# Reworking the tail's second batch norm: statistics taken from PSUM, six results kept in their banks, a new split of work between engines, and separate banks for the final transposes

A Trainium2 kernel in raw Bass, reviewed for correctness before it was run.

## The reference

~~~python
import numpy as np
import jax
import jax.numpy as jnp
def _softmax(x, axis=-1):
    return jax.nn.softmax(x, axis=axis)
def _gelu(x):
    return jax.nn.gelu(x, approximate=True)
def _silu(x):
    return jax.nn.silu(x)
def _sigmoid(x):
    return jax.nn.sigmoid(x)
def _layernorm(x, axis=-1, eps=1e-05):
    m = jnp.mean(x, axis=axis, keepdims=True)
    v = jnp.var(x, axis=axis, keepdims=True)
    return (x - m) / jnp.sqrt(v + eps)
def _scatter_add(tgt, idx, src, axis=0):
    return tgt.at[idx].add(src)
def _segment_sum(src, seg, n):
    return jax.ops.segment_sum(src, seg, n)
kernel_name = 'mk_adj_preln_d2_adj_r2_bd4ff5'
def setup_inputs(seed: int=0):
    np.random.seed(seed)
    _w = jnp.asarray
    def _rec_inputs():
        import jax
        import jax.numpy as jnp
        _gk = jax.random.key(seed)
        x = -0.000125 + 0.9999 * jax.random.normal(jax.random.fold_in(_gk, 1), (16, 512, 128), jnp.float32)
        _a = jax.random.bernoulli(jax.random.fold_in(_gk, 2), 0.015625, (512, 512))
        _a = jnp.logical_or(_a, jnp.swapaxes(_a, -1, -2))
        _a = jnp.logical_or(_a, jnp.eye(512, dtype=bool))
        _af = _a.astype(jnp.float32)
        _af = _af * jax.random.uniform(jax.random.fold_in(_gk, 3), (512, 512), jnp.float32, 0.05, 0.000488281)
        adj = _af
        return (x, adj)
    x, adj = _rec_inputs()
    def _L0_gnn_setup():
        import jax, jax.numpy as jnp
        import numpy as np
        B, T, D, H = (64, 1024, 128, 128)
        MAX_SKIP = 4
        def _lstm_last(Wih, Whh, bih, bhh, xs):
            N, _, Hd = xs.shape
            bias = bih + bhh
            def step(carry, x_t):
                h, c = carry
                g = x_t @ Wih.T + h @ Whh.T + bias
                i, f, gg, o = jnp.split(g, 4, axis=-1)
                c = jax.nn.sigmoid(f) * c + jax.nn.sigmoid(i) * jnp.tanh(gg)
                h = jax.nn.sigmoid(o) * jnp.tanh(c)
                return ((h, c), None)
            init = (jnp.zeros((N, Hd), xs.dtype), jnp.zeros((N, Hd), xs.dtype))
            (h_last, _), _ = jax.lax.scan(step, init, jnp.swapaxes(xs, 0, 1))
            return h_last
        key = jax.random.key(seed)
        ks = jax.random.split(key, 8)
        s = 0.05
        x = jax.random.normal(ks[0], (B, T, D), jnp.float32)
        adj = jax.random.uniform(ks[1], (T, T), jnp.float32) / T
        Wg0 = jax.random.normal(ks[2], (D, H), jnp.float32) * s
        bg0 = jnp.zeros((H,), jnp.float32)
        Wg1 = jax.random.normal(ks[3], (H, H), jnp.float32) * s
        bg1 = jnp.zeros((H,), jnp.float32)
        Wih = jax.random.normal(ks[4], (MAX_SKIP, 4 * H, H), jnp.float32) * s
        Whh = jax.random.normal(ks[5], (MAX_SKIP, 4 * H, H), jnp.float32) * s
        bih = jax.random.normal(ks[6], (MAX_SKIP, 4 * H), jnp.float32) * s
        bhh = jax.random.normal(ks[7], (MAX_SKIP, 4 * H), jnp.float32) * s
        return dict(x=x, adj=adj, Wg0=Wg0, bg0=bg0, Wg1=Wg1, bg1=bg1, Wih=Wih, Whh=Whh, bih=bih, bhh=bhh)
    _L0_gnn_all = _L0_gnn_setup()
    _L0_gnn_in = {k: v for k, v in _L0_gnn_all.items() if k in ('Wg0', 'bg0', 'Wg1', 'bg1', 'Wih', 'Whh', 'bih', 'bhh')}
    del _L0_gnn_all
    def _L1_gnn_setup():
        import jax, jax.numpy as jnp
        import numpy as np
        EPS = 1e-05
        def _batchnorm(x, gamma, beta):
            mu = jnp.mean(x, axis=0)
            var = jnp.var(x, axis=0)
            return (x - mu) * jax.lax.rsqrt(var + EPS) * gamma + beta
        key = jax.random.key(seed)
        ks = jax.random.split(key, 4)
        b, n, d, h, o = (32, 1024, 128, 256, 128)
        features = jax.random.normal(ks[0], (b, n, d), dtype=jnp.float32)
        A = jax.random.uniform(ks[1], (n, n), dtype=jnp.float32)
        lim1 = float(np.sqrt(6.0 / (d + h)))
        W1 = jax.random.uniform(ks[2], (h, d), minval=-lim1, maxval=lim1, dtype=jnp.float32)
        b1 = jnp.zeros((h,), jnp.float32)
        lim2 = float(np.sqrt(6.0 / (h + o)))
        W2 = jax.random.uniform(ks[3], (o, h), minval=-lim2, maxval=lim2, dtype=jnp.float32)
        b2 = jnp.zeros((o,), jnp.float32)
        g1 = jnp.ones((h,), jnp.float32)
        be1 = jnp.zeros((h,), jnp.float32)
        g2 = jnp.ones((o,), jnp.float32)
        be2 = jnp.zeros((o,), jnp.float32)
        return {'features': features, 'A': A, 'W1': W1, 'b1': b1, 'g1': g1, 'be1': be1, 'W2': W2, 'b2': b2, 'g2': g2, 'be2': be2}
    _L1_gnn_all = _L1_gnn_setup()
    _L1_gnn_in = {k: v for k, v in _L1_gnn_all.items() if k in ('W1', 'b1', 'g1', 'be1', 'W2', 'b2', 'g2', 'be2')}
    del _L1_gnn_all
    return {'x': x, 'adj': adj, 'L0_gnn_Wg0': _L0_gnn_in['Wg0'], 'L0_gnn_bg0': _L0_gnn_in['bg0'], 'L0_gnn_Wg1': _L0_gnn_in['Wg1'], 'L0_gnn_bg1': _L0_gnn_in['bg1'], 'L0_gnn_Wih': _L0_gnn_in['Wih'], 'L0_gnn_Whh': _L0_gnn_in['Whh'], 'L0_gnn_bih': _L0_gnn_in['bih'], 'L0_gnn_bhh': _L0_gnn_in['bhh'], 'L1_gnn_W1': _L1_gnn_in['W1'], 'L1_gnn_b1': _L1_gnn_in['b1'], 'L1_gnn_g1': _L1_gnn_in['g1'], 'L1_gnn_be1': _L1_gnn_in['be1'], 'L1_gnn_W2': _L1_gnn_in['W2'], 'L1_gnn_b2': _L1_gnn_in['b2'], 'L1_gnn_g2': _L1_gnn_in['g2'], 'L1_gnn_be2': _L1_gnn_in['be2']}
def reference(x, adj, L0_gnn_Wg0, L0_gnn_bg0, L0_gnn_Wg1, L0_gnn_bg1, L0_gnn_Wih, L0_gnn_Whh, L0_gnn_bih, L0_gnn_bhh, L1_gnn_W1, L1_gnn_b1, L1_gnn_g1, L1_gnn_be1, L1_gnn_W2, L1_gnn_b2, L1_gnn_g2, L1_gnn_be2):
    import jax
    import jax.numpy as jnp
    def _L0_gnn_ref(x, adj, Wg0, bg0, Wg1, bg1, Wih, Whh, bih, bhh):
        import jax, jax.numpy as jnp
        import numpy as np
        B, T, D, H = (64, 1024, 128, 128)
        MAX_SKIP = 4
        def _lstm_last(Wih, Whh, bih, bhh, xs):
            N, _, Hd = xs.shape
            bias = bih + bhh
            def step(carry, x_t):
                h, c = carry
                g = x_t @ Wih.T + h @ Whh.T + bias
                i, f, gg, o = jnp.split(g, 4, axis=-1)
                c = jax.nn.sigmoid(f) * c + jax.nn.sigmoid(i) * jnp.tanh(gg)
                h = jax.nn.sigmoid(o) * jnp.tanh(c)
                return ((h, c), None)
            init = (jnp.zeros((N, Hd), xs.dtype), jnp.zeros((N, Hd), xs.dtype))
            (h_last, _), _ = jax.lax.scan(step, init, jnp.swapaxes(xs, 0, 1))
            return h_last
        h = jax.nn.relu(jnp.einsum('ts,bsh->bth', adj, x @ Wg0 + bg0))
        h = jax.nn.relu(jnp.einsum('ts,bsh->bth', adj, h @ Wg1 + bg1))
        Bv, Tv, Hd = h.shape
        for p in range(1, MAX_SKIP + 1):
            nw = Tv // p
            wins = h[:, :nw * p, :].reshape(Bv * nw, p, Hd)
            last = _lstm_last(Wih[p - 1], Whh[p - 1], bih[p - 1], bhh[p - 1], wins)
            idx = jnp.arange(nw) * p + (p - 1)
            h = h.at[:, idx, :].set(last.reshape(Bv, nw, Hd))
        return h
    def _L1_gnn_ref(features, A, W1, b1, g1, be1, W2, b2, g2, be2):
        import jax, jax.numpy as jnp
        import numpy as np
        EPS = 1e-05
        def _batchnorm(x, gamma, beta):
            mu = jnp.mean(x, axis=0)
            var = jnp.var(x, axis=0)
            return (x - mu) * jax.lax.rsqrt(var + EPS) * gamma + beta
        b, n, d = features.shape
        A_norm = A + jnp.eye(n, dtype=A.dtype)
        deg = jnp.sum(A_norm, axis=0) + jnp.sum(A_norm, axis=1) - jnp.diagonal(A_norm)
        dinv = jax.lax.rsqrt(deg)
        A_hat = A_norm * dinv[:, None] * dinv[None, :]
        agg = jnp.einsum('nm,bmd->bnd', A_hat, features)
        x = agg.reshape(-1, d)
        h = jax.nn.relu(_batchnorm(x @ W1.T + b1, g1, be1))
        out = h @ W2.T + b2
        out = _batchnorm(out, g2, be2)
        return out.reshape(b, n, -1)
    h = jnp.maximum(_layernorm(x, axis=-1), 0.0)
    x = x + _L0_gnn_ref(h, adj, L0_gnn_Wg0, L0_gnn_bg0, L0_gnn_Wg1, L0_gnn_bg1, L0_gnn_Wih, L0_gnn_Whh, L0_gnn_bih, L0_gnn_bhh)
    h = jnp.maximum(_layernorm(x, axis=-1), 0.0)
    x = x + _L1_gnn_ref(h, adj, L1_gnn_W1, L1_gnn_b1, L1_gnn_g1, L1_gnn_be1, L1_gnn_W2, L1_gnn_b2, L1_gnn_g2, L1_gnn_be2)
    return x
_drawn_inputs = setup_inputs
def setup_inputs(seed=0):
    import zlib
    import numpy as np
    out = dict(_drawn_inputs(seed))
    spreads = {'L0_gnn_bg0': (0.0, 0.8),
     'L0_gnn_bg1': (0.0, 0.8),
     'L1_gnn_b1': (0.0, 0.8),
     'L1_gnn_g1': (1.0, 0.2),
     'L1_gnn_be1': (0.0, 0.1),
     'L1_gnn_b2': (0.0, 0.8),
     'L1_gnn_g2': (1.0, 0.2),
     'L1_gnn_be2': (0.0, 0.1)}
    factors = {'L0_gnn_Wg0': 8.0, 'L0_gnn_Wg1': 8.0, 'L0_gnn_Wih': 6.272, 'L0_gnn_Whh': 8.0}
    for name, (base, spread) in spreads.items():
        noise = np.random.default_rng([zlib.crc32(name.encode()), seed]).standard_normal(out[name].shape)
        drawn = base * np.exp(spread * noise) if base else spread * noise
        out[name] = jnp.asarray(drawn.astype(out[name].dtype))
    for name, factor in factors.items():
        out[name] = (out[name] * factor).astype(out[name].dtype)
    return out
~~~

## The kernel before

This version passed the check below.

Parts that the change does not touch are left out, as marked.

~~~python
import concourse.bass as bass
from concourse import mybir
from contextlib import ExitStack
F32 = mybir.dt.float32
F32R = mybir.dt.float32r
ALU = mybir.AluOpType
ACT = mybir.ActivationFunctionType
AX = mybir.AxisListType
EPS = 1e-5
P = 128
CHUNKS = 4
T = CHUNKS * P
BATCHES = 16
PER_ROUND = 4
ROUNDS = BATCHES // PER_ROUND
HALVES = 2
MAX_SKIP = 4
CHAINS = 2
SUBS = PER_ROUND // CHAINS
I_GATE, F_GATE, G_GATE, O_GATE = range(4)
STEPS = [(1, 0, 0, 1), (1, 0, 1, 1)] + [(p, s, 0, 2) for p in range(2, MAX_SKIP + 1) for s in range(p)]
ORDER = ([(chain, s) for chain in range(CHAINS) for s in range(SUBS)]
         + [(chain, s) for s in range(SUBS, len(STEPS)) for chain in range(CHAINS)])
N_SLOTS = ROUNDS * len(ORDER)
TURNS = [(r, chain, *STEPS[s]) for r in range(ROUNDS) for chain, s in ORDER]
N_TURNS = len(TURNS)
def tile_of(g):
    return g % CHAINS
def gates_of(step):
    return (I_GATE, G_GATE, O_GATE) if step == 0 else (F_GATE, I_GATE, G_GATE, O_GATE)
GATES_BEFORE, LATER_BEFORE, FIRST_BEFORE = [0], [0], [0]
for _t in TURNS:
# ... lines 33 to 35 left out
N_GATES = GATES_BEFORE[-1]
STEP_AT, CLASS_AT, LATER_CLASS_AT, PREV, LAST, EVEN_AT, STATES_AT = {}, {}, {}, {}, {}, {}, {}
for _n, (_r, _chain, _p, _step, _sub, _) in enumerate(TURNS):
    PREV[_n] = _n - CHAINS if _n >= CHAINS else None
    LAST[_r, _chain] = _n
    if _p >= 3 and _step + 1 < _p:
# ... lines 42 to 49 left out
    elif _p < MAX_SKIP:
        CLASS_AT[_r, _chain, _p + 1, 0] = len(CLASS_AT) + 1
N_STEPS = len(STEP_AT)
N_CLASSES = len(CLASS_AT)
N_LATER_CLASSES = len(LATER_CLASS_AT)
N_FIRST = FIRST_BEFORE[-1]
GATE_BANKS = 6
SETUP_BANKS = 4
BUSY_FOR_ADJ, BUSY_FOR_BN1, BUSY_FOR_BN2 = 11, 20, 16
LATE = BATCHES - PER_ROUND
SPILLED = BATCHES - 2 * PER_ROUND
END_ORDER = list(range(SPILLED, LATE)) + list(range(SPILLED)) + list(range(LATE, BATCHES))
WHOLE = (0, 4, 8, 12)
SPLIT = tuple(k for k in range(BATCHES) if k not in WHOLE)
DVE_HALVES = ((1, 0), (1, 1))
ACT_HALVES = ()
POOL_HALVES = tuple((k, half) for k in SPLIT for half in range(HALVES) if (k, half) not in DVE_HALVES + ACT_HALVES)
def halves_to(halves, k):
    return sum(j <= k for j, _ in halves)
AGG0, LIN0, LIN1, AGG1 = range(4)
EARLY = PER_ROUND
PRE_POS = {"stats": (-5, 4, 7, 13), "norm": (-2, 6, 10, 16),
           AGG0: (0, 8, 13, 18), LIN0: (1, 10, 14, 19), LIN1: (2, 11, 15, 20), AGG1: (4, 12, 17, 21)}
POST_POS = {"turn": (0, 1, 2, 3), "agg": (6, 9, 14, 19), "hid0": (7, 10, 16, 20), "hid1": (8, 11, 17, 21),
            "norm": (5, 7, 12, 17), "stats": (3, 5, 9, 15)}
IN_PROLOGUE = [(kind, EARLY + b) for kind, spots in PRE_POS.items() for b in range(PER_ROUND) if spots[b] < 0]
PRE_AFTER = [[(kind, n) for kind, spots in PRE_POS.items() for n in range(EARLY, BATCHES)
              if len(ORDER) * (n // PER_ROUND - 1) + spots[n % PER_ROUND] == slot] for slot in range(N_SLOTS)]
LEFT = LATE - 1
POST_AFTER = [[(kind, n) for kind, spots in POST_POS.items() for n in range(LATE)
               if (n < LEFT or kind in ("turn", "stats", "norm")) and len(ORDER) * (n // PER_ROUND + 1) + spots[n % PER_ROUND] == slot] for slot in range(N_SLOTS)]
DINV_DIAG, DINV_ROWS = 2, 4
HAT_CHUNK = (5, 9, 12, 17)
DEG_ROWS, DEG_HI, DEG_LO, DEG_DIAG = range(4)
SPLITS = (AGG0, LIN0, LIN1, AGG1, "turn", "agg")
def makes_parts(slot):
    return slot < N_SLOTS and TURNS[slot][2] >= 3 and TURNS[slot][3] + 1 < TURNS[slot][2]
NORMS_AFTER = [[at for at in (slot - 1, slot) if at >= 0 and makes_parts(at + 1) == (at < slot)] for slot in range(N_SLOTS)]
def batch_of(r, chain, sub):
    return PER_ROUND * r + SUBS * chain + sub
def class_count(r, chain, p):
    return CLASS_AT[(r, chain, 1, SUBS - 1) if p == 2 else (r, chain, p, 0)]
def build(nc, x, adj, Wg0, bg0, Wg1, bg1, Wih, Whh, bih, bhh, W1, b1, g1, be1, W2, b2, g2, be2, out):
    x_rows = x.rearrange("b (p c) d -> b p (c d)", c=CHUNKS)
    out_rows = out.rearrange("b (p c) d -> b p (c d)", c=CHUNKS)
    z_dram = nc.dram_tensor("z_spill", (SPILLED, P, HALVES * T), F32).ap()
    x1_dram = nc.dram_tensor("x1_spill", (LATE, P, T), F32).ap()
    whole = ExitStack()
    main = ExitStack()
    with whole:
        def sb(name, shape, dt=F32, ctx=whole):
            return ctx.enter_context(nc.sbuf_tensor(name, shape, dt))
        def pair(name, shape, ctx=whole):
            return [sb(f"{name}_{part}", shape, F32R, ctx) for part in ("hi", "lo")]
        def sem(name):
            return whole.enter_context(nc.semaphore(name))
# ... lines 106 to 146 left out
        whh = pair("whh", [P, MAX_SKIP - 1, 4, P], main)
        by_class = pair("by_class", [P, CHAINS, T * SUBS], main)
        hstep = pair("hstep", [P, CHAINS, T], main)
        gate = sb("gate", [P, CHAINS, 4, T], F32, main)
        cell = sb("cell", [P, CHAINS, T], F32, main)
        y_last = [y_post[:, :], cell[:, 0, :]]
        main.close()
        z_back = sb("z_back", [P, SPILLED + PER_ROUND, HALVES * T])
        sb("z_pad", [P, HALVES * T])
        x1_back = sb("x1_back", [P, LATE, T])
        hid = [pair(f"hid{i}", [P, HALVES, T]) for i in range(3)]
        bn1 = sb("bn1", [P, 6, HALVES])
        bn2 = sb("bn2", [P, 6, 1])
        adj_raw = x1
        wih_raw = z_ring[:, 0:2, :].rearrange("p a (t d) -> p (a t) d", d=P)
        whh_raw = z_ring[:, 2:4, :].rearrange("p a (t d) -> p (a t) d", d=P)
        h32_flat = h32[:, :, :, :].rearrange("p c t s -> p (c t s)")
        w1_raw = h32_flat[:, 0:HALVES * P].rearrange("p (a d) -> p a d", a=HALVES)
        w2_raw = h32_flat[:, T:T + HALVES * P].rearrange("p (a d) -> p a d", a=HALVES)
        wg_raw = h32_flat[:, 2 * T:2 * T + 2 * P].rearrange("p (a d) -> p a d", a=2)
        hat_t = z_ring[:, 0, 0:T]
        deg_fix = y_post[:, :].rearrange("p (c q) -> p c q", c=CHUNKS)
        gate_ps = [whole.enter_context(nc.psum_tensor(f"gate_ps{i}", [P, T], F32)) for i in range(GATE_BANKS)]
        pre_ps = whole.enter_context(nc.psum_tensor("pre_ps", [P, T], F32))
        post_ps = whole.enter_context(nc.psum_tensor("post_ps", [P, T], F32))
        TURN_PS = {LATE: pre_ps, LATE + 1: post_ps, LATE + 2: gate_ps[1], LATE + 3: gate_ps[2]}
        AGG_PS = {LEFT: gate_ps[0], LATE: gate_ps[5], LATE + 1: pre_ps, LATE + 2: post_ps, LATE + 3: gate_ps[5]}
        HID_PS = {LEFT: (gate_ps[3], gate_ps[4]), LATE: (gate_ps[0], gate_ps[1]), LATE + 1: (gate_ps[2], gate_ps[3]),
                  LATE + 2: (gate_ps[4], pre_ps), LATE + 3: (gate_ps[0], gate_ps[1])}
        def f32(ap):
            return ap.bitcast(F32)
        consts_ready = sem("consts_ready")
        adj_in, small_in, wlin_in, wg_in, bias_in = (
            sem(n) for n in ("adj_in", "small_in", "wlin_in", "wg_in", "bias_in"))
        wih_in = [sem(f"wih_in{p}") for p in range(MAX_SKIP)]
        whh_in = [sem(f"whh_in{p}") for p in range(MAX_SKIP - 1)]
        setup_mm, setup_hi, setup_lo = sem("setup_mm"), sem("setup_hi"), sem("setup_lo")
        rows_hi, rows_ready = sem("rows_hi"), sem("rows_ready")
        wg_hi, wg_ready = sem("wg_hi"), sem("wg_ready")
        diag_part, deg_ready, deg_sum = sem("diag_part"), sem("deg_ready"), sem("deg_sum")
        dinv_ready, dscale_ready, dinv_mm, hat_part, hat_ready = (
            sem("dinv_ready"), sem("dscale_ready"), sem("dinv_mm"), sem("hat_part"), sem("hat_ready"))
# ... lines 189 to 198 left out
        z_out = [sem(f"z_out{i}") for i in range(PER_ROUND)]
        turn_mm, x1_ready = sem("turn_mm"), sem("x1_ready")
        tail_rstd, tail_y = sem("tail_rstd"), sem("tail_y")
        post_stats, post_y, post_nhi, post_nlo = (sem(f"post_{n}") for n in ("stats", "y", "nhi", "nlo"))
        agg_mm, agg_hi, agg_lo = sem("agg_mm"), sem("agg_hi"), sem("agg_lo")
        hid_mm, z_ready, z_stats = sem("hid_mm"), sem("z_ready"), sem("z_stats")
        z_in = [sem(f"z_in{i}") for i in range(SPILLED)]
        x1b_in = sem("x1b_in")
        bn1_mv, bn1_var, bn1_rstd, bn1_scale, bn1_part, bn1_ready = (
            sem(f"bn1_{n}") for n in ("mv", "var", "rstd", "scale", "part", "ready"))
        bn2_mv, bn2_var, bn2_rstd, bn2_scale, bn2_part, bn2_ready = (
            sem(f"bn2_{n}") for n in ("mv", "var", "rstd", "scale", "part", "ready"))
        t_dve, whole_ready, t_pool, hid_hi, hid_lo, out_mm, z2_ready, z2_stats = (
            sem(n) for n in ("t_dve", "whole_ready", "t_pool", "hid_hi", "hid_lo", "out_mm", "z2_ready", "z2_stats"))
        y_act, y_pool, fin_mm, fin_ready, stored = (
            sem(n) for n in ("y_act", "y_pool", "fin_mm", "fin_ready", "stored"))
        BANKS = ([("adj", c) for c in range(CHUNKS)] + [("rowsum", 0), ("vec", 0)]
                 + [("wih", p) for p in range(MAX_SKIP)] + [("whh", p) for p in range(MAX_SKIP - 1)] + [("wlin", 0)])
        BANK_AT = {kind_i: k for k, kind_i in enumerate(BANKS)}
        PROLOGUE = ([("stats", 0), ("bank", 0), ("norm", 0), ("stats", 1), ("bank", 1), ("bank", 2), ("bank", 3),
                     ("norm", 1), ("stats", 2), (AGG0, 0), ("rows", 0), ("bank", 4), ("rows", 1), (AGG0, 1), (LIN0, 0),
                     ("bank", 5), ("norm", 2), ("stats", 3), ("bank", 6), (LIN0, 1), (AGG0, 2), ("norm", 3),
                     ("bank", 7), (LIN1, 0), (LIN1, 1), (LIN0, 2), ("bank", 8), ("deg", DEG_ROWS), (AGG0, 3), ("deg", DEG_HI), (AGG1, 0), ("bank", 9),
                     (LIN0, 3), (LIN1, 2), ("deg", DEG_LO), (AGG1, 1), ("bank", 10)]
                    + [(kind, n) for kind, n in IN_PROLOGUE if kind == "stats"]
# ... lines 224 to 227 left out
        UNITS = [(n, kind) for kind, n in PROLOGUE if kind in (AGG0, LIN0, LIN1, AGG1)]
        def pre_number(n, k):
            return UNITS.index((n, k)) if n < EARLY else 4 * n + k
        SPLIT_UNITS = [unit for unit in UNITS if unit[1] != LIN0]
        def parts_number(n, k):
            return SPLIT_UNITS.index((n, k)) if n < EARLY else 3 * n + (AGG0, LIN1, AGG1).index(k)
        def prologue_ps(n):
            return (pre_ps, post_ps, gate_ps[SETUP_BANKS], gate_ps[SETUP_BANKS + 1])[n]
        def z_new(n):
            return z_ring[:, n % PER_ROUND, :] if n < LATE else z_back[:, n - PER_ROUND, :]
        def z_end(n):
            return z_back[:, n, :] if n < SPILLED else z_new(n)
        def x1_end(n):
            return x1_back[:, n, :] if n < LATE else x1[:, n % PER_ROUND, :]
        def class_of(chain, q, c):
            count = T // q
# ... lines 244 to 254 left out
        def _(pool):
# ... lines 256 to 264 left out
            nc.gpsimd.memset(ones_f[:, :], 1.0).then_inc(consts_ready, 1)
            def norm_scale(n, mv, ln, stats):
                pool.wait_ge(stats, n + 1)
                nc.gpsimd.tensor_tensor(ln[:, 0, :], mv[:, :, 1], eps[:, :], ALU.add)
                nc.gpsimd.tensor_tensor(ln[:, 2, :], mv[:, :, 0], minus_one[:, :], ALU.mult)
                nc.gpsimd.drain()
                return nc.gpsimd.tensor_tensor(ln[:, 1, :], ln[:, 0, :], minus_half[:, :], ALU.pow)
            def layer_norm(n, y, src, mv, ln, stats, ready):
                norm_scale(n, mv, ln, stats)
                nc.gpsimd.drain()
                for c in range(CHUNKS):
                    last = nc.gpsimd.tensor_scalar(y[:, c * P:(c + 1) * P], src[:, c * P:(c + 1) * P],
                                                   ln[:, 2, c:c + 1], ln[:, 1, c:c + 1], ALU.add, ALU.mult)
                last.then_inc(ready, 1)
            def norm_pre(n):
                layer_norm(n, x_pre[:, n % 2, :], x_pre[:, n % 2, :], mv_pre[n % 2], ln_pre[n % 2], pre_stats, pre_y)
# ... lines 281 to 289 left out
            pool.wait_ge(deg_sum, 1)
            nc.gpsimd.tensor_tensor(deg[:, DEG_ROWS, :], deg[:, DEG_ROWS, :], deg[:, DEG_LO, :], ALU.add).then_inc(deg_sum, 1)
            pool.wait_ge(deg_sum, 2)
            nc.gpsimd.tensor_tensor(deg[:, DEG_ROWS, :], deg[:, DEG_ROWS, :], ones_f[:, 0:CHUNKS], ALU.add).then_inc(deg_sum, 1)
            pool.wait_ge(deg_sum, 3)
            nc.gpsimd.tensor_tensor(dinv[:, :], deg[:, DEG_ROWS, :], minus_half[:, :], ALU.pow).then_inc(dinv_ready, 1)
# ... lines 296 to 310 left out
            for n in range(LATE, LATE + 2):
                norm_scale(n, mv_post[n % 2], ln_post[n % 2], post_stats).then_inc(tail_rstd, 1)
            for n in range(LATE + 2, BATCHES):
                norm_post(n, y_last[n % 2])
            def batch_norm(bn, var, rstd):
                nc.gpsimd.tensor_tensor(bn[:, 3, :], bn[:, 2, :], minus_half[:, 0:bn.shape[2]], ALU.pow)\
                    .then_inc(rstd, 1)
            pool.wait_ge(bn1_var, 1)
            batch_norm(bn1, bn1_var, bn1_rstd)
            pool.wait_ge(bn1_ready, 1)
            for k, b in enumerate(END_ORDER):
                if b < SPILLED:
                    pool.wait_ge(z_in[b], 16)
                for half in range(HALVES):
                    if (k, half) in POOL_HALVES:
                        zz = z_end(b)[:, half * T:(half + 1) * T]
                        nc.gpsimd.tensor_scalar(zz, zz, bn1[:, 4, half:half + 1], bn1[:, 5, half:half + 1],
                                                ALU.mult, ALU.add).then_inc(t_pool, 1)
            pool.wait_ge(bn2_var, 1)
            batch_norm(bn2, bn2_var, bn2_rstd)
            pool.wait_ge(bn2_ready, 1)
            for k, b in enumerate(END_ORDER):
                if k % 3 == 2:
                    zz = z_end(b)
                    nc.gpsimd.tensor_scalar(zz[:, T:2 * T], zz[:, 0:T], bn2[:, 4, 0:1], bn2[:, 5, 0:1],
                                            ALU.mult, ALU.add).then_inc(y_pool, 1)
        @block.sync
        def _(sp):
            sp.dma_start(x_pre[:, 0, :], x_rows[0]).then_inc(xpre_in[0], 16)
            sp.dma_start(adj_raw[:, :, :], adj.rearrange("(p c) s -> p c s", c=CHUNKS)).then_inc(adj_in, 16)
            sp.dma_start(x_pre[:, 1, :], x_rows[1]).then_inc(xpre_in[1], 16)
            sp.dma_start(vec_rows[0:16, :], bih.rearrange("p (g h) -> (p g) h", g=4)).then_inc(small_in, 16)
            sp.dma_start(bhh_rows[:, :], bhh.rearrange("p (g h) -> (p g) h", g=4)).then_inc(small_in, 16)
            for row, v in ((V_B1, b1), (V_G1, g1), (V_BE1, be1)):
                sp.dma_start(vec_rows[row:row + 2, :], v.rearrange("(a h) -> a h", a=HALVES)).then_inc(small_in, 16)
            for row, v in ((V_B2, b2), (V_G2, g2), (V_BE2, be2), (V_BE2 + 1, be2)):
                sp.dma_start(vec_rows[row:row + 1, :], v.rearrange("(a h) -> a h", a=1)).then_inc(small_in, 16)
            for p in range(MAX_SKIP):
# ... lines 349 to 369 left out
            for r in range(ROUNDS):
# ... lines 371 to 379 left out
                else:
                    sp.wait_ge(pre_lo, 3 * BATCHES)
                    for b in range(SPILLED):
                        if b < PER_ROUND:
# ... lines 384 to 416 left out
            for k, b in enumerate(END_ORDER):
                sp.wait_ge(fin_ready, k + 1)
                sp.dma_start(out_rows[b], x1_end(b)).then_inc(stored, 16)
            sp.wait_ge(stored, 16 * BATCHES)
        @block.scalar
        def _(act):
# ... lines 423 to 444 left out
            def bank_hi(k):
# ... lines 446 to 469 left out
                last.then_inc(setup_hi, 1)
            def normed(n, y, dst, ready, done, count=None):
                act.wait_ge(ready, n + 1 if count is None else count)
                nc.scalar.activation(dst[0][:, :, :].rearrange("p c d -> p (c d)"), y, ACT.Relu).then_inc(done, 1)
            def pre_unit(k, q, b, ps, i):
# ... lines 475 to 490 left out
            def hid_out(n, half, ps):
# ... lines 492 to 494 left out
                nc.scalar.activation(z_new(n)[:, half * T:(half + 1) * T], ps[:, :], ACT.Identity,
                                     bias=vec[:, V_B1 + half:V_B1 + half + 1]).then_inc(z_ready, 1)
            def agg_out(n, ps, i):
                act.wait_ge(agg_mm, n + 1)
# ... lines 499 to 573 left out
            tail_hid(LATE + 3)
            def z2_out(k):
                act.wait_ge(out_mm, k + 1)
                nc.scalar.activation(z_end(END_ORDER[k])[:, 0:T], gate_ps[k % GATE_BANKS][:, :], ACT.Identity,
                                     bias=vec[:, V_B2:V_B2 + 1]).then_inc(z2_ready, 1)
            def whole_batch(k):
                b = END_ORDER[k]
                if b < SPILLED:
                    act.wait_ge(z_in[b], 16)
                for half in range(HALVES):
                    zz = z_end(b)[:, half * T:(half + 1) * T]
                    nc.scalar.activation(zz, zz, ACT.Relu, bias=bn1[:, 5, half:half + 1],
                                         scale=bn1[:, 4, half:half + 1]).then_inc(whole_ready, 1)
            act.wait_ge(bn1_ready, 1)
            whole_batch(0)
            for k, b in enumerate(END_ORDER):
                if k in SPLIT:
                    j = SPLIT.index(k)
                    act.wait_ge(t_dve, halves_to(DVE_HALVES, k))
                    if halves_to(POOL_HALVES, k):
                        act.wait_ge(t_pool, halves_to(POOL_HALVES, k))
                    if j >= 3:
                        act.wait_ge(out_mm, SPLIT[j - 3] + 1)
                    nc.scalar.activation(hid[j % 3][0][:, :, :].rearrange("p a t -> p (a t)"), z_end(b), ACT.Relu)\
                        .then_inc(hid_hi, 1)
                if k + 1 in WHOLE:
                    whole_batch(k + 1)
                if k >= 2:
                    z2_out(k - 2)
            z2_out(BATCHES - 2)
            z2_out(BATCHES - 1)
            act.wait_ge(bn2_ready, 1)
            for k, b in enumerate(END_ORDER):
                if k % 3 != 2:
                    zz = z_end(b)
                    nc.scalar.activation(zz[:, T:2 * T], zz[:, 0:T], ACT.Identity, bias=bn2[:, 5, 0:1],
                                         scale=bn2[:, 4, 0:1]).then_inc(y_act, 1)
        @block.vector
        def _(dve):
            def low(dst, src, hi, relu=False):
                if relu:
                    return nc.vector.scalar_tensor_tensor(out=dst, in0=src, scalar=0.0, in1=f32(hi),
                                                          op0=ALU.max, op1=ALU.subtract)
                return nc.vector.tensor_tensor(dst, src, f32(hi), ALU.subtract)
            def rows_lo_parts(i):
                if i == 0:
                    dve.wait_ge(wg_hi, 1)
# ... lines 621 to 629 left out
            def bank_lo(k):
                kind, i = BANKS[k]
                dve.wait_ge(setup_hi, k + 1)
                ps = gate_ps[k % SETUP_BANKS]
                if kind == "adj":
                    last = low(adj_t[1][:, i, :], ps[:, :], adj_t[0][:, i, :])
                elif kind == "vec":
                    last = nc.vector.tensor_tensor(gate_bias[:, :], ps[:, 32:48], vec[:, 0:16], ALU.add)
                elif kind == "rowsum":
                    last = low(rowsum_row[32:33, :], ps[32:33, :], rowsum_row[32:33, :])
# ... lines 640 to 651 left out
                last.then_inc(setup_lo, 1)
            def stats(src, bn, mv, ready):
                for c in range(CHUNKS):
                    nc.vector.bn_stats(bn[:, c, :], src[:, c * P:(c + 1) * P])
                nc.vector.drain()
                for c in range(CHUNKS):
                    last = nc.vector.bn_aggr(mv[:, c, :], bn[:, c, :])
                last.then_inc(ready, 1)
            def stats_pre(n):
                dve.wait_ge(xpre_in[n % 2], 16 * (n // 2 + 1))
# ... lines 662 to 701 left out
            def turned(n, ps):
                dve.wait_ge(turn_mm, n + 1)
                dve.wait_ge(x1_in[n % PER_ROUND], 16 * (n // PER_ROUND + 1))
                mine = x1[:, n % PER_ROUND, :]
                nc.vector.tensor_tensor(mine, ps[:, :], mine, ALU.add).then_inc(x1_ready, 1)
            def agg_out(n, ps, i):
                dve.wait_ge(agg_hi, n + 1)
                low(agg[i][1][:, :], ps[:, :], agg[i][0][:, :]).then_inc(agg_lo, 1)
            def hid_stats(n, half):
                dve.wait_ge(z_ready, 2 * n + half + 1)
                nc.vector.bn_stats(stats1[:, half, n, :], z_new(n)[:, half * T:(half + 1) * T]).then_inc(z_stats, 1)
            def hat_chunk(c):
                if c >= 1:
# ... lines 715 to 721 left out
                nc.vector.scalar_tensor_tensor(out=hat_t[:, :], in0=hat_t[:, :], scalar=dinv[:, c:c + 1],
                                               in1=post_ps[:, :], op0=ALU.mult, op1=ALU.mult).then_inc(hat_part, 1)
                dve.wait_ge(hat_part, 5 * c + 3)
                nc.vector.tensor_copy(hat[0][:, c, :], hat_t[:, :]).then_inc(hat_part, 1)
# ... lines 726 to 738 left out
            def lstm_turn(g):
# ... lines 740 to 753 left out
                if step > 0:
                    m = LATER_BEFORE[g]
                    dve.wait_ge(gates_act, k + 1)
                    nc.vector.tensor_tensor(c_, f_, c_, ALU.mult).then_inc(fc_done, 1)
                    dve.wait_ge(gates_act, k + 3)
                    nc.vector.tensor_tensor(i_, i_, g_, ALU.mult).then_inc(ig_done, 1)
                    dve.wait_ge(fc_done, m + 1)
                    dve.wait_ge(ig_done, m + 1)
                    nc.vector.tensor_tensor(c_, c_, i_, ALU.add).then_inc(cell_ready, 1)
                else:
                    if PREV[g] is not None and TURNS[PREV[g]][2] == 1:
                        dve.wait_ge(even_done, FIRST_BEFORE[PREV[g] + 1])
                    dve.wait_ge(gates_act, k + 2)
                    nc.vector.tensor_tensor(c_, i_, g_, ALU.mult).then_inc(cell_ready, 1)
                dve.wait_ge(tanh_ready, g + 1)
                if step < p - 1:
                    hi, lo = (part[:, chain, 0:size] for part in hstep)
                    nc.vector.tensor_tensor(i_, o_, g_, ALU.mult).then_inc(h_done, 1)
                    dve.wait_ge(h_done, g + 1)
                    nc.vector.tensor_copy(hi, i_).then_inc(step_hi, 1)
                    dve.wait_ge(step_hi, STEP_AT[g])
                    low(lo, i_, hi).then_inc(step_lo, 1)
                elif p == 1:
                    hi, lo = (part[:, chain, :].rearrange("h (t b) -> h t b", b=SUBS)[:, :, sub] for part in by_class)
                    nc.vector.tensor_tensor(c_, o_, g_, ALU.mult).then_inc(h_done, 1)
                    dve.wait_ge(h_done, g + 1)
                    nc.vector.tensor_copy(hi, c_).then_inc(class_hi, 1)
# ... lines 781 to 815 left out
            def tail_y_of(n):
                dve.wait_ge(tail_rstd, n - LATE + 1)
                for c in range(CHUNKS):
                    last = nc.vector.tensor_scalar(y_last[n % 2][:, c * P:(c + 1) * P],
                                                   x1[:, n % PER_ROUND, c * P:(c + 1) * P], ln_post[n % 2][:, 2, c:c + 1],
                                                   ln_post[n % 2][:, 1, c:c + 1], ALU.add, ALU.mult)
                last.then_inc(tail_y, 1)
            def tail_norm(n):
# ... lines 824 to 839 left out
            stats_post(LATE + 3)
            agg_out(LATE, AGG_PS[LATE], 0)
            tail_norm(LATE + 2)
            agg_out(LATE + 1, AGG_PS[LATE + 1], 1)
            tail_hid(LEFT)
            tail_norm(LATE + 3)
            tail_hid(LATE)
            agg_out(LATE + 2, AGG_PS[LATE + 2], 0)
            tail_hid(LATE + 1)
            agg_out(LATE + 3, AGG_PS[LATE + 3], 1)
            tail_hid(LATE + 2)
            tail_hid(LATE + 3)
            def batch_norm(groups, bn, gamma, beta, mv, var, rstd, scale, part, ready):
                for a, group in enumerate(groups):
                    last = nc.vector.bn_aggr(bn[:, 0:2, a], group)
                last.then_inc(mv, 1)
                dve.wait_ge(mv, 1)
                nc.vector.tensor_scalar(bn[:, 2, :], bn[:, 1, :], EPS, None, ALU.add).then_inc(var, 1)
                nc.vector.tensor_scalar(bn[:, 0, :], bn[:, 0, :], -1.0, None, ALU.mult).then_inc(part, 1)
                dve.wait_ge(rstd, 1)
                nc.vector.tensor_tensor(bn[:, 4, :], bn[:, 3, :], gamma, ALU.mult).then_inc(scale, 1)
                dve.wait_ge(part, 1)
                dve.wait_ge(scale, 1)
                for a in range(len(groups)):
                    last = nc.vector.scalar_tensor_tensor(out=bn[:, 5, a:a + 1], in0=bn[:, 0, a:a + 1],
                                                          scalar=bn[:, 4, a:a + 1], in1=beta[:, a:a + 1],
                                                          op0=ALU.mult, op1=ALU.add)
                last.then_inc(ready, 1)
            dve.wait_ge(z_stats, 2 * BATCHES)
            batch_norm([stats1[:, a, :, :].rearrange("p b s -> p (b s)") for a in range(HALVES)], bn1,
                       vec[:, V_G1:V_G1 + 2], vec[:, V_BE1:V_BE1 + 2],
                       bn1_mv, bn1_var, bn1_rstd, bn1_scale, bn1_part, bn1_ready)
            dve.wait_ge(bn1_ready, 1)
            def hid_t(k, half):
                b = END_ORDER[k]
                if b < SPILLED:
                    dve.wait_ge(z_in[b], 16)
                zz = z_end(b)[:, half * T:(half + 1) * T]
                nc.vector.tensor_scalar(zz, zz, bn1[:, 4, half:half + 1], bn1[:, 5, half:half + 1], ALU.mult, ALU.add)\
                    .then_inc(t_dve, 1)
            def z2_stat(k):
                dve.wait_ge(z2_ready, k + 1)
                nc.vector.bn_stats(stats2[:, k, :], z_end(END_ORDER[k])[:, 0:T]).then_inc(z2_stats, 1)
            for k, half in DVE_HALVES:
                hid_t(k, half)
            for k, b in enumerate(END_ORDER):
                if k in SPLIT:
                    j = SPLIT.index(k)
                    dve.wait_ge(hid_hi, j + 1)
                    hi, lo = (part[:, :, :].rearrange("p a t -> p (a t)") for part in hid[j % 3])
                    low(lo, z_end(b), hi, relu=True).then_inc(hid_lo, 1)
                if k >= 3:
                    z2_stat(k - 3)
            z2_stat(BATCHES - 3)
            z2_stat(BATCHES - 2)
            z2_stat(BATCHES - 1)
            dve.wait_ge(z2_stats, BATCHES)
            batch_norm([stats2[:, :, :].rearrange("p b s -> p (b s)")], bn2, vec[:, V_G2:V_G2 + 1],
                       vec[:, V_BE2:V_BE2 + 1], bn2_mv, bn2_var, bn2_rstd, bn2_scale, bn2_part, bn2_ready)
            dve.wait_ge(x1b_in, 16)
            for k, b in enumerate(END_ORDER):
                dve.wait_ge(fin_mm, k + 1)
                nc.vector.tensor_tensor(x1_end(b), gate_ps[k % GATE_BANKS][:, :], x1_end(b), ALU.add)\
                    .then_inc(fin_ready, 1)
        @block.tensor
        def _(pe):
            def product(ps, w, m, start, stop):
                nc.tensor.matmul(ps, w[0], m[0], start=start, stop=False)
                nc.tensor.matmul(ps, w[1], m[0], start=False, stop=False)
                return nc.tensor.matmul(ps, w[0], m[1], start=False, stop=stop)
            def busy(count):
                for _ in range(count):
                    nc.tensor.matmul(post_ps[:, :], ones_r[:, :], bg1_row[:, :], start=True, stop=True)
            def bank(k):
                kind, i = BANKS[k]
                if k >= SETUP_BANKS:
                    pe.wait_ge(setup_lo, k - SETUP_BANKS + 1)
                ps = gate_ps[k % SETUP_BANKS]
                if kind == "adj":
                    if i == 0:
                        pe.wait_ge(adj_in, 16)
                        pe.wait_ge(consts_ready, 3)
                    for c in range(CHUNKS):
                        last = nc.tensor.transpose(ps[:, c::CHUNKS], adj_raw[:, c, i::CHUNKS], ident[:, :])
                elif kind == "vec":
                    pe.wait_ge(small_in, 9 * 16)
                    nc.tensor.transpose(ps[:, 0:26], vec_rows[:, :], ident[0:26, 0:26])
                    last = nc.tensor.transpose(ps[:, 32:48], bhh_rows[:, :], ident[0:16, 0:16])
                elif kind == "rowsum":
                    pe.wait_ge(setup_lo, CHUNKS)
                    for c in range(CHUNKS):
                        nc.tensor.matmul(ps[:, :], ones_r[:, :], adj_t[0][:, c, :], start=c == 0, stop=False)
                        last = nc.tensor.matmul(ps[:, :], ones_r[:, :], adj_t[1][:, c, :], start=False,
                                                stop=c == CHUNKS - 1)
                elif kind in ("wih", "whh"):
# ... lines 935 to 1010 left out
            def lstm_turn(g):
# ... lines 1012 to 1025 left out
                for j, gt in enumerate(gates_of(step)):
# ... lines 1027 to 1029 left out
                    if k >= GATE_BANKS:
                        pe.wait_ge(gates_act, k - GATE_BANKS + 1)
                    ps = gate_ps[k % GATE_BANKS][:, 0:size]
                    last = product(ps, [part[:, p - 1, gt, :] for part in wih], inputs, True, step == 0)
# ... lines 1034 to 1064 left out
            def tail_hid(n):
                pe.wait_ge(agg_lo, n + 1)
                for half in range(HALVES):
                    hid_mms(half, HID_PS[n][half], n % 2)
            pe.wait_ge(pre_lo, 3 * BATCHES)
            turn(LATE, TURN_PS[LATE])
            pe.wait_ge(z_ready, 2 * LEFT)
# ... lines 1072 to 1083 left out
            pe.wait_ge(x1_ready, LATE + 4)
            pe.wait_ge(z_ready, 2 * LEFT + 1)
            tail_hid(LATE + 1)
            agg_mms(LATE + 3, AGG_PS[LATE + 3], 1)
            pe.wait_ge(z_ready, 2 * LEFT + 2)
            tail_hid(LATE + 2)
            pe.wait_ge(z_ready, 2 * LATE + 2)
            tail_hid(LATE + 3)
            busy(BUSY_FOR_BN1)
            pe.wait_ge(z_ready, 2 * BATCHES)
            for k in range(BATCHES):
                if k >= GATE_BANKS:
                    pe.wait_ge(z2_ready, k - GATE_BANKS + 1)
                ps = gate_ps[k % GATE_BANKS][:, :]
                if k in WHOLE:
                    for half in range(HALVES):
                        pe.wait_ge(whole_ready, HALVES * WHOLE.index(k) + half + 1)
                        last = nc.tensor.matmul(ps, w2_f[:, half, :], z_end(END_ORDER[k])[:, half * T:(half + 1) * T],
                                                start=half == 0, stop=half == HALVES - 1)
                else:
                    j = SPLIT.index(k)
                    pe.wait_ge(hid_lo, j + 1)
                    for half in range(HALVES):
                        last = product(ps, [part[:, half, :] for part in w2], [part[:, half, :] for part in hid[j % 3]],
                                       half == 0, half == HALVES - 1)
                last.then_inc(out_mm, 1)
            busy(BUSY_FOR_BN2)
            pe.wait_ge(z2_ready, BATCHES)
            for k, b in enumerate(END_ORDER):
                if k % 3 == 2:
                    pe.wait_ge(y_pool, k // 3 + 1)
                else:
                    pe.wait_ge(y_act, k - (k + 1) // 3 + 1)
                if k >= GATE_BANKS:
                    pe.wait_ge(fin_ready, k - GATE_BANKS + 1)
                for c in range(CHUNKS):
                    last = nc.tensor.transpose(gate_ps[k % GATE_BANKS][:, c * P:(c + 1) * P],
                                               z_end(b)[:, T + c:2 * T:CHUNKS], ident[:, :])
                last.then_inc(fin_mm, 1)
_INS = ['x', 'adj'] + ['L0_gnn_' + n for n in ('Wg0', 'bg0', 'Wg1', 'bg1', 'Wih', 'Whh', 'bih', 'bhh')] \
    + ['L1_gnn_' + n for n in ('W1', 'b1', 'g1', 'be1', 'W2', 'b2', 'g2', 'be2')]
def kernel(**inputs):
    import numpy as np
    import concourse.bacc as bacc
    from concourse.bass_utils import run_bass_kernel_spmd
    nc = bacc.Bacc("TRN2", target_bir_lowering=False, num_devices=1)
    arrays, args = {}, []
    for name in _INS:
        a = np.ascontiguousarray(inputs[name])
        arrays[f"in_{name}"] = a
        args.append(nc.dram_tensor(f"in_{name}", a.shape, mybir.dt.from_np(a.dtype), kind="ExternalInput").ap())
    out = nc.dram_tensor("out", inputs["x"].shape, F32, kind="ExternalOutput").ap()
    build(nc, *args, out)
    r = run_bass_kernel_spmd(nc, [arrays], core_ids=[0])
    return r.results[0]["out"]
~~~

## The change

The change shortens the tail after the second linear layer. VectorE takes the batch-norm statistics straight from the matmul banks, so it no longer waits for ScalarE to copy each result to SBUF. The last six results stay in PSUM and are normalised from there with a bias that folds in `b2`. Three of the other ten are copied by VectorE and seven by ScalarE. Half of the batches now use the unsplit fp32 matmul, and the final transposes alternate between `pre_ps` and `post_ps`, so the gate banks can hold the kept results.

~~~diff
--- before.py
+++ after.py
@@ -58,13 +58,20 @@
 BUSY_FOR_ADJ, BUSY_FOR_BN1, BUSY_FOR_BN2 = 11, 20, 16
 LATE = BATCHES - PER_ROUND
 SPILLED = BATCHES - 2 * PER_ROUND
 END_ORDER = list(range(SPILLED, LATE)) + list(range(SPILLED)) + list(range(LATE, BATCHES))
-WHOLE = (0, 4, 8, 12)
+WHOLE = tuple(range(0, BATCHES, 2))
+KEPT_Z2 = tuple(range(BATCHES - GATE_BANKS, BATCHES))
+DVE_Z2 = (2, 5, 8)
+ACT_Z2 = tuple(k for k in range(BATCHES) if k not in KEPT_Z2 + DVE_Z2)
+POOL_Y = (2, 5, 8)
+ACT_Y = tuple(k for k in range(BATCHES) if k not in POOL_Y)
 SPLIT = tuple(k for k in range(BATCHES) if k not in WHOLE)
 DVE_HALVES = ((1, 0), (1, 1))
 ACT_HALVES = ()
 POOL_HALVES = tuple((k, half) for k in SPLIT for half in range(HALVES) if (k, half) not in DVE_HALVES + ACT_HALVES)
+def count_to(some, k):
+    return sum(j <= k for j in some)
 def halves_to(halves, k):
     return sum(j <= k for j, _ in halves)
 AGG0, LIN0, LIN1, AGG1 = range(4)
 EARLY = PER_ROUND
@@ -155,9 +162,9 @@
         sb("z_pad", [P, HALVES * T])
         x1_back = sb("x1_back", [P, LATE, T])
         hid = [pair(f"hid{i}", [P, HALVES, T]) for i in range(3)]
         bn1 = sb("bn1", [P, 6, HALVES])
-        bn2 = sb("bn2", [P, 6, 1])
+        bn2 = sb("bn2", [P, 7, 1])
         adj_raw = x1
         wih_raw = z_ring[:, 0:2, :].rearrange("p a (t d) -> p (a t) d", d=P)
         whh_raw = z_ring[:, 2:4, :].rearrange("p a (t d) -> p (a t) d", d=P)
         h32_flat = h32[:, :, :, :].rearrange("p c t s -> p (c t s)")
@@ -172,8 +179,9 @@
         TURN_PS = {LATE: pre_ps, LATE + 1: post_ps, LATE + 2: gate_ps[1], LATE + 3: gate_ps[2]}
         AGG_PS = {LEFT: gate_ps[0], LATE: gate_ps[5], LATE + 1: pre_ps, LATE + 2: post_ps, LATE + 3: gate_ps[5]}
         HID_PS = {LEFT: (gate_ps[3], gate_ps[4]), LATE: (gate_ps[0], gate_ps[1]), LATE + 1: (gate_ps[2], gate_ps[3]),
                   LATE + 2: (gate_ps[4], pre_ps), LATE + 3: (gate_ps[0], gate_ps[1])}
+        fin_ps = [pre_ps, post_ps]
         def f32(ap):
             return ap.bitcast(F32)
         consts_ready = sem("consts_ready")
         adj_in, small_in, wlin_in, wg_in, bias_in = (
@@ -207,8 +215,9 @@
         bn1_mv, bn1_var, bn1_rstd, bn1_scale, bn1_part, bn1_ready = (
             sem(f"bn1_{n}") for n in ("mv", "var", "rstd", "scale", "part", "ready"))
         bn2_mv, bn2_var, bn2_rstd, bn2_scale, bn2_part, bn2_ready = (
             sem(f"bn2_{n}") for n in ("mv", "var", "rstd", "scale", "part", "ready"))
+        bn2_kept = sem("bn2_kept")
         t_dve, whole_ready, t_pool, hid_hi, hid_lo, out_mm, z2_ready, z2_stats = (
             sem(n) for n in ("t_dve", "whole_ready", "t_pool", "hid_hi", "hid_lo", "out_mm", "z2_ready", "z2_stats"))
         y_act, y_pool, fin_mm, fin_ready, stored = (
             sem(n) for n in ("y_act", "y_pool", "fin_mm", "fin_ready", "stored"))
@@ -329,9 +338,9 @@
             pool.wait_ge(bn2_var, 1)
             batch_norm(bn2, bn2_var, bn2_rstd)
             pool.wait_ge(bn2_ready, 1)
             for k, b in enumerate(END_ORDER):
-                if k % 3 == 2:
+                if k in POOL_Y:
                     zz = z_end(b)
                     nc.gpsimd.tensor_scalar(zz[:, T:2 * T], zz[:, 0:T], bn2[:, 4, 0:1], bn2[:, 5, 0:1],
                                             ALU.mult, ALU.add).then_inc(y_pool, 1)
         @block.sync
@@ -597,16 +606,19 @@
                     nc.scalar.activation(hid[j % 3][0][:, :, :].rearrange("p a t -> p (a t)"), z_end(b), ACT.Relu)\
                         .then_inc(hid_hi, 1)
                 if k + 1 in WHOLE:
                     whole_batch(k + 1)
-                if k >= 2:
+                if k - 2 in ACT_Z2:
                     z2_out(k - 2)
-            z2_out(BATCHES - 2)
-            z2_out(BATCHES - 1)
             act.wait_ge(bn2_ready, 1)
-            for k, b in enumerate(END_ORDER):
-                if k % 3 != 2:
-                    zz = z_end(b)
+            for k in ACT_Y:
+                zz = z_end(END_ORDER[k])
+                if k in KEPT_Z2:
+                    if k == KEPT_Z2[0]:
+                        act.wait_ge(bn2_kept, 1)
+                    nc.scalar.activation(zz[:, T:2 * T], gate_ps[k % GATE_BANKS][:, :], ACT.Identity,
+                                         bias=bn2[:, 6, 0:1], scale=bn2[:, 4, 0:1]).then_inc(y_act, 1)
+                else:
                     nc.scalar.activation(zz[:, T:2 * T], zz[:, 0:T], ACT.Identity, bias=bn2[:, 5, 0:1],
                                          scale=bn2[:, 4, 0:1]).then_inc(y_act, 1)
         @block.vector
         def _(dve):
@@ -848,15 +860,16 @@
             tail_hid(LATE + 1)
             agg_out(LATE + 3, AGG_PS[LATE + 3], 1)
             tail_hid(LATE + 2)
             tail_hid(LATE + 3)
-            def batch_norm(groups, bn, gamma, beta, mv, var, rstd, scale, part, ready):
+            def batch_norm(groups, bn, gamma, beta, mv, var, rstd, scale, part, ready, bias=0.0):
                 for a, group in enumerate(groups):
                     last = nc.vector.bn_aggr(bn[:, 0:2, a], group)
                 last.then_inc(mv, 1)
                 dve.wait_ge(mv, 1)
                 nc.vector.tensor_scalar(bn[:, 2, :], bn[:, 1, :], EPS, None, ALU.add).then_inc(var, 1)
-                nc.vector.tensor_scalar(bn[:, 0, :], bn[:, 0, :], -1.0, None, ALU.mult).then_inc(part, 1)
+                nc.vector.tensor_scalar(bn[:, 0, :], bn[:, 0, :], bias, -1.0, ALU.add, ALU.mult)\
+                    .then_inc(part, 1)
                 dve.wait_ge(rstd, 1)
                 nc.vector.tensor_tensor(bn[:, 4, :], bn[:, 3, :], gamma, ALU.mult).then_inc(scale, 1)
                 dve.wait_ge(part, 1)
                 dve.wait_ge(scale, 1)
@@ -877,30 +890,36 @@
                 zz = z_end(b)[:, half * T:(half + 1) * T]
                 nc.vector.tensor_scalar(zz, zz, bn1[:, 4, half:half + 1], bn1[:, 5, half:half + 1], ALU.mult, ALU.add)\
                     .then_inc(t_dve, 1)
             def z2_stat(k):
-                dve.wait_ge(z2_ready, k + 1)
-                nc.vector.bn_stats(stats2[:, k, :], z_end(END_ORDER[k])[:, 0:T]).then_inc(z2_stats, 1)
+                dve.wait_ge(out_mm, k + 1)
+                ps = gate_ps[k % GATE_BANKS][:, :]
+                if k in DVE_Z2:
+                    nc.vector.tensor_scalar(z_end(END_ORDER[k])[:, 0:T], ps, vec[:, V_B2:V_B2 + 1], None, ALU.add)
+                nc.vector.bn_stats(stats2[:, k, :], ps).then_inc(z2_stats, 1)
             for k, half in DVE_HALVES:
                 hid_t(k, half)
             for k, b in enumerate(END_ORDER):
                 if k in SPLIT:
                     j = SPLIT.index(k)
                     dve.wait_ge(hid_hi, j + 1)
                     hi, lo = (part[:, :, :].rearrange("p a t -> p (a t)") for part in hid[j % 3])
                     low(lo, z_end(b), hi, relu=True).then_inc(hid_lo, 1)
-                if k >= 3:
-                    z2_stat(k - 3)
-            z2_stat(BATCHES - 3)
+                if k >= 2:
+                    z2_stat(k - 2)
             z2_stat(BATCHES - 2)
             z2_stat(BATCHES - 1)
             dve.wait_ge(z2_stats, BATCHES)
             batch_norm([stats2[:, :, :].rearrange("p b s -> p (b s)")], bn2, vec[:, V_G2:V_G2 + 1],
-                       vec[:, V_BE2:V_BE2 + 1], bn2_mv, bn2_var, bn2_rstd, bn2_scale, bn2_part, bn2_ready)
+                       vec[:, V_BE2:V_BE2 + 1], bn2_mv, bn2_var, bn2_rstd, bn2_scale, bn2_part, bn2_ready,
+                       vec[:, V_B2:V_B2 + 1])
+            dve.wait_ge(bn2_ready, 1)
+            nc.vector.scalar_tensor_tensor(out=bn2[:, 6, :], in0=vec[:, V_B2:V_B2 + 1], scalar=bn2[:, 4, 0:1],
+                                           in1=bn2[:, 5, :], op0=ALU.mult, op1=ALU.add).then_inc(bn2_kept, 1)
             dve.wait_ge(x1b_in, 16)
             for k, b in enumerate(END_ORDER):
                 dve.wait_ge(fin_mm, k + 1)
-                nc.vector.tensor_tensor(x1_end(b), gate_ps[k % GATE_BANKS][:, :], x1_end(b), ALU.add)\
+                nc.vector.tensor_tensor(x1_end(b), fin_ps[k % 2][:, :], x1_end(b), ALU.add)\
                     .then_inc(fin_ready, 1)
         @block.tensor
         def _(pe):
             def product(ps, w, m, start, stop):
@@ -1092,9 +1111,11 @@
             busy(BUSY_FOR_BN1)
             pe.wait_ge(z_ready, 2 * BATCHES)
             for k in range(BATCHES):
                 if k >= GATE_BANKS:
-                    pe.wait_ge(z2_ready, k - GATE_BANKS + 1)
+                    pe.wait_ge(z2_stats, k - GATE_BANKS + 1)
+                    if count_to(ACT_Z2, k - GATE_BANKS):
+                        pe.wait_ge(z2_ready, count_to(ACT_Z2, k - GATE_BANKS))
                 ps = gate_ps[k % GATE_BANKS][:, :]
                 if k in WHOLE:
                     for half in range(HALVES):
                         pe.wait_ge(whole_ready, HALVES * WHOLE.index(k) + half + 1)
@@ -1107,18 +1128,17 @@
                         last = product(ps, [part[:, half, :] for part in w2], [part[:, half, :] for part in hid[j % 3]],
                                        half == 0, half == HALVES - 1)
                 last.then_inc(out_mm, 1)
             busy(BUSY_FOR_BN2)
-            pe.wait_ge(z2_ready, BATCHES)
             for k, b in enumerate(END_ORDER):
-                if k % 3 == 2:
-                    pe.wait_ge(y_pool, k // 3 + 1)
-                else:
-                    pe.wait_ge(y_act, k - (k + 1) // 3 + 1)
-                if k >= GATE_BANKS:
-                    pe.wait_ge(fin_ready, k - GATE_BANKS + 1)
+                if k in POOL_Y:
+                    pe.wait_ge(y_pool, count_to(POOL_Y, k))
+                else:
+                    pe.wait_ge(y_act, count_to(ACT_Y, k))
+                if k >= 2:
+                    pe.wait_ge(fin_ready, k - 1)
                 for c in range(CHUNKS):
-                    last = nc.tensor.transpose(gate_ps[k % GATE_BANKS][:, c * P:(c + 1) * P],
+                    last = nc.tensor.transpose(fin_ps[k % 2][:, c * P:(c + 1) * P],
                                                z_end(b)[:, T + c:2 * T:CHUNKS], ident[:, :])
                 last.then_inc(fin_mm, 1)
 _INS = ['x', 'adj'] + ['L0_gnn_' + n for n in ('Wg0', 'bg0', 'Wg1', 'bg1', 'Wih', 'Whh', 'bih', 'bhh')] \
     + ['L1_gnn_' + n for n in ('W1', 'b1', 'g1', 'be1', 'W2', 'b2', 'g2', 'be2')]
~~~

## The check

The check is the build for the chip, then a run in the instruction-level simulator with its race detector on. The run must end, and the outputs must be finite and agree with the reference within bounds. The ways it can end:

A. it passes
B. a data race: two accesses to the same memory (SBUF, PSUM or DRAM) that nothing orders, a PSUM bank conflict among them
C. a semaphore race: a wait that different increments can meet, or an increment or clear that is not ordered with a wait and can change what the wait sees
D. deadlock or hang: instructions wait on each other for ever, whether the build finds the cycle, the simulator stops, or the run times out
E. NaN or inf turns up in an output or on the way
F. wrong values: finite, but they differ from the reference by more than the check allows
G. a read of memory that was never written or still holds another tile's data, or an access out of bounds
H. the build refuses the kernel: no space, an operand or instruction that the hardware rules do not allow, or a check of the builder such as low-precision accumulation
I. the chip stops the program with an error

## The review, before the run

**Sets.**
- `WHOLE` is the even k and `SPLIT` the odd k.
- `KEPT_Z2` is 10..15, `DVE_Z2` is (2, 5, 8), and `ACT_Z2` is (0, 1, 3, 4, 6, 7, 9).
- Every k below 10 has exactly one copier. The largest `ACT_Z2` entry, 9, is reached at loop step 11.

**Bank reuse in the second linear.** Before overwriting `gate_ps[k % 6]`, PE waits `z2_stats >= k - 5` and `z2_ready >= count_to(ACT_Z2, k - 6)`. At k = 15 these are 10 and 7, and `z2_ready` reaches exactly 7. The VectorE copy precedes its `bn_stats`, so `z2_stats` covers it. Safe.

**Deadlock.** ScalarE and VectorE both handle result k-2 at step k, while PE needs only result k-6 released. The `hid` ring wait `out_mm >= SPLIT[j - 3] + 1` is 2 at j=3 and 10 at j=7. Both are already reachable. `whole_batch(k + 1)` runs before the `z2_out` that could block. No cycle.

**SBUF reuse of `z_end`.**
- The first half is overwritten only after `out_mm >= k + 1`. That follows PE's reads for whole batches, and the ScalarE and VectorE reads (`hid_hi`, `hid_lo`) for split ones.
- ScalarE's later read of its own copy no longer goes through `z2_stats`. It is still ordered: PE's matmul 15 waits `z2_ready >= 7`, then `out_mm`, `z2_stats` and `bn2_ready` follow.
- GpSimd reads VectorE's copies for 2, 5 and 8 after `bn2_ready`. Safe.

**Final phase.**
- `count_to(POOL_Y, k)` and `count_to(ACT_Y, k)` match the order of the increments.
- `fin_ps[k % 2]` is reused after `fin_ready >= k - 1`, so result k-2 has been read.
- `pre_ps` is free after `z_ready >= 2 * BATCHES`. `post_ps` was already free for `busy`.
- The kept banks 4, 5, 0, 1, 2, 3 are not overwritten, since the transposes have left the gate banks.

**Numerics.** With m the mean of the unbiased result, row 0 becomes -(m + b2) and row 5 is -(m + b2)·scale + beta. Copied results include b2. Kept results use row 6 = b2·scale + row 5. Both forms agree, and the variance is unaffected by the bias. `bn2` has seven rows and index 6 fits. `dve.wait_ge(bn2_ready, 1)` guards the row 6 read, and `bn2_kept` guards its use.

**Least trusted place: `z2_out(k)` against `z2_stat(k)`.** Before, `z2_stat` waited on `z2_ready` and read SBUF, so only ScalarE read the bank. Now ScalarE does `act.wait_ge(out_mm, k + 1)` and reads `gate_ps[k % GATE_BANKS]` on all 128 partitions. VectorE does `dve.wait_ge(out_mm, k + 1)` and runs `bn_stats` on that bank.

Both are released by the same increment, and no semaphore orders one against the other. This holds for k = 0, 1, 3, 4, 6, 7, 9. Both engines take result k-2 at the same step, so overlap is likely.

The bytes are only read, so this is not an ordinary data race. The Trainium skill's PSUM page, however, says ScalarE and VectorE must not access one bank and quadrant together, reads against reads included, and that the chip reports a collision. A detector that follows that rule rejects the first such pair, on `gate_ps[0]`. A detector that needs a write in the pair would let it through, and the rest looks sound. Results 2, 5 and 8 escape because VectorE does both reads. The kept ones escape because ScalarE reads after `bn2_kept`.

A 0.37, B 0.54, C 0.01, D 0.02, E 0.01, F 0.02, G 0.01, H 0.02, I 0.00

Forecast: B.

## The result

The version failed with a data race.

~~~text
PsumBankConflict: PSUM bank conflict (core 0): Activation READ(gate_ps0) and the earlier DVE READ(gate_ps0) both use PSUM bank 0, partitions 0-31, and nothing orders them: the earlier instruction is DVE instruction #905 and engine Activation is only synchronized with DVE instructions through #903. Two engines may not access one 2048-byte PSUM bank within the same 32-partition quadrant at the same time, reads included and whether or not their bytes overlap (here partitions 0-127 on DVE and 0-127 on Activation): the bank is one single-ported RAM per partition and the hardware does not arbitrate. On trn2 the NEFF runs to completion and NRT reports TRAINIUM_NC_ERROR_TYPE_PSUM_COLLISION (NRT_EXEC_COMPLETED_WITH_ERR, code 1004), a colliding read can return corrupted data and a colliding Activation or DVE write is mostly dropped; measured for every pairing of a PE write, an Activation read or write and a DVE read or write in one block, clean across quadrants and across banks. Order the two with a semaphore wait, or put them on different banks. (neuron-cc's scheduler fences such pairs, in a pass concourse does not run; Tile serializes the accesses to each PSUM bank.)
Prior Instruction I-3853 : DVE BNStats wait:S[out_mm]>=1 out=[dt.float32@stats2_set:[[96, 128], [1, 6]]] in=[dt.float32@gate_ps0_set:[[512, 128], [1, 512]]]  update:S[z2_stats]++1
Current Instruction I-2091 : ACT Activation wait:S[out_mm]>=1 out=[dt.float32@z_ring_set:[[4096, 128], [1, 512]]] in=[dt.float32@gate_ps0_set:[[512, 128], [1, 512]], dt.float32@vec_set+22:[[26, 128], [1, 1]], 1, 0] func=ActivationFunctionType.Identity  update:S[z2_ready]++1
~~~

## The repair

A later version passed the same check. Against the failing version:

~~~diff
--- before.py
+++ after.py
@@ -885,19 +885,22 @@
             dve.wait_ge(bn1_ready, 1)
             def hid_t(k, half):
                 b = END_ORDER[k]
                 if b < SPILLED:
                     dve.wait_ge(z_in[b], 16)
                 zz = z_end(b)[:, half * T:(half + 1) * T]
                 nc.vector.tensor_scalar(zz, zz, bn1[:, 4, half:half + 1], bn1[:, 5, half:half + 1], ALU.mult, ALU.add)\
                     .then_inc(t_dve, 1)
             def z2_stat(k):
-                dve.wait_ge(out_mm, k + 1)
+                if k in ACT_Z2:
+                    dve.wait_ge(z2_ready, count_to(ACT_Z2, k))
+                else:
+                    dve.wait_ge(out_mm, k + 1)
                 ps = gate_ps[k % GATE_BANKS][:, :]
                 if k in DVE_Z2:
                     nc.vector.tensor_scalar(z_end(END_ORDER[k])[:, 0:T], ps, vec[:, V_B2:V_B2 + 1], None, ALU.add)
                 nc.vector.bn_stats(stats2[:, k, :], ps).then_inc(z2_stats, 1)
             for k, half in DVE_HALVES:
                 hid_t(k, half)
             for k, b in enumerate(END_ORDER):
                 if k in SPLIT:
                     j = SPLIT.index(k)
@@ -1107,20 +1110,18 @@
             pe.wait_ge(z_ready, 2 * LEFT + 2)
             tail_hid(LATE + 2)
             pe.wait_ge(z_ready, 2 * LATE + 2)
             tail_hid(LATE + 3)
             busy(BUSY_FOR_BN1)
             pe.wait_ge(z_ready, 2 * BATCHES)
             for k in range(BATCHES):
                 if k >= GATE_BANKS:
                     pe.wait_ge(z2_stats, k - GATE_BANKS + 1)
-                    if count_to(ACT_Z2, k - GATE_BANKS):
-                        pe.wait_ge(z2_ready, count_to(ACT_Z2, k - GATE_BANKS))
                 ps = gate_ps[k % GATE_BANKS][:, :]
                 if k in WHOLE:
                     for half in range(HALVES):
                         pe.wait_ge(whole_ready, HALVES * WHOLE.index(k) + half + 1)
                         last = nc.tensor.matmul(ps, w2_f[:, half, :], z_end(END_ORDER[k])[:, half * T:(half + 1) * T],
                                                 start=half == 0, stop=half == HALVES - 1)
                 else:
                     j = SPLIT.index(k)
                     pe.wait_ge(hid_lo, j + 1)
~~~

## Which parts matter

Each of these was run through the same check:

- only the part of the repair at lines 894 to 894 (from `dve.wait_ge(out_mm, k + 1)`) of the failing version: passed the check
- only the part of the repair at lines 1116 to 1117 (from `if count_to(ACT_Z2, k - GATE_BANKS):`) of the failing version: failed with a data race, as before

## Why

**The fault.** The change moved the statistics from SBUF to PSUM. Before, `z2_stat` waited `z2_ready >= k + 1` and ran `bn_stats` on `z_end(END_ORDER[k])[:, 0:T]`, so ScalarE alone read the result bank at this stage. Afterwards `z2_stat` contains:

- `dve.wait_ge(out_mm, k + 1)`
- `nc.vector.bn_stats(stats2[:, k, :], ps).then_inc(z2_stats, 1)`, with `ps` being `gate_ps[k % GATE_BANKS]`

`z2_out`, which the change left alone, waits `act.wait_ge(out_mm, k + 1)` and reads the same bank. For each k in `ACT_Z2` = (0, 1, 3, 4, 6, 7, 9), both engines therefore start from the same `out_mm` increment, and nothing places one after the other.

**How the message comes about.** Both printed instructions carry `S[out_mm]>=1`, which is k + 1 with k = 0, and both read all 512 columns of `gate_ps0` on 128 partitions. The Activation writes the start of `z_ring`. That also fits k = 0, since `END_ORDER[0]` is 8 and `z_new(8)` is `z_ring[:, 0, :]`.

ScalarE reaches `z2_out(0)` at its loop step 2. Its last wait on VectorE before that is `act.wait_ge(t_dve, halves_to(DVE_HALVES, k))` at k = 1, which is satisfied by the second `hid_t`. After that instruction VectorE runs `low(...)` for k = 1 and then `bn_stats` for k = 0. The message's "only synchronized with DVE instructions through #903" against #905 fits this order. Neither engine's progress past `out_mm` is known to the other, so the detector reports a PSUM bank conflict. It counts two reads.

The other nine results escape. For k in `DVE_Z2`, VectorE does both the copy and the statistics. For k in `KEPT_Z2`, ScalarE reads the bank only after `bn2_ready` and `bn2_kept`, which come after all the statistics.

**The repair.** The replacement at line 894 makes VectorE wait `z2_ready >= count_to(ACT_Z2, k)` when k is in `ACT_Z2`. ScalarE is the only engine that increments `z2_ready`, once per `z2_out` in ascending k. The count for k is therefore reached only when the copy of result k has completed, because the increment is attached to that activation. The two reads of one bank are then strictly ordered. This cures the conflict rather than hiding it. This part alone passed the check.

Removing the two PE lines, `if count_to(ACT_Z2, k - GATE_BANKS):` and its wait, does not touch the fault. Alone it failed with a data race as before. With line 894 repaired, the removed wait is redundant: `z2_stats >= k - GATE_BANKS + 1` already implies that ScalarE has finished with result k - 6 wherever it copies it. Even without that repair, the `hid_lo` or `whole_ready` wait before matmul k rests on a ScalarE instruction that comes after `z2_out(k - 6)` in program order, so the code shows no unordered overwrite there, and no run reports one.

**Not settled.** The runs do not show what the added wait costs in time, since seven of the sixteen statistics again follow a ScalarE copy. The opposite order, with `z2_out` waiting on `z2_stats`, was not run.

## On a chip

Yes, where the two reads overlap in time, and both are released by the same `out_mm` increment. The Trainium skill's PSUM page reports that ScalarE and VectorE reads of one bank and quadrant raised `PSUM_COLLISION` on every measured execute, with status 1004 and mostly wrong data for the readers. This kernel itself was not run on a chip, so the actual overlap is not measured.

## The review in hindsight

The forecast was right in both letter and place. The deciding step was to set the two waits side by side: "Both are released by the same increment, and no semaphore orders one against the other." It listed the seven affected k, named `gate_ps[0]` as the first bank, and explained why the copied-by-VectorE and kept results escape. The tool message confirms the pair, the bank and the trip.

The one soft spot is the 0.37 left on a pass, resting on "A detector that needs a write in the pair would let it through." The PSUM rule cited in the same paragraph counts reads against reads, and the check's own letter B lists a PSUM bank conflict, so that doubt could have been smaller.

The claim that the other semaphores and the numerics were sound is consistent with the run that changed only line 894 and passed.

## What to carry to other kernels

When a consumer is moved from an SBUF copy to the PSUM bank itself, list every engine that now reads or writes that bank and find the semaphore that orders each pair, reads included. Two engines waiting on the same producer increment are ordered after the producer but not, by that wait, against each other. Ordering one reader behind the other's own completion increment was enough here, and that wait then also covered the bank's next overwrite.
